# A change to a kernel

A Trainium2 kernel in raw Bass for eight cores. Each change is traced through the code before it is run; then its result is given, and at the end why.

## The inputs

From the reference program:

~~~python
kernel_name = 'mk_perceiver_d1_seqx_r4_0a1b65'
~~~

The reference program's inputs, by name, type and shape, before any split over the cores:

~~~text
x: float32 [8, 64, 256]
ctx_1024: float32 [8, 1601, 256]
L0_xattn_Wq: float32 [256, 256]
L0_xattn_Wk: float32 [256, 256]
L0_xattn_Wv: float32 [256, 256]
L0_xattn_gru_wih: float32 [768, 256]
L0_xattn_gru_whh: float32 [768, 256]
L0_xattn_gru_bih: float32 [768]
L0_xattn_gru_bhh: float32 [768]
L0_xattn_slot_norm_w: float32 [256]
L0_xattn_input_norm_w: float32 [256]
L0_attn_Wq: float32 [256, 1024]
L0_attn_Wkv: float32 [256, 2048]
L0_attn_Wout: float32 [1024, 256]
L0_attn_b_out: float32 [256]
L0_attn_pos_emb: float32 [64, 64]
L0_ffn_gate_w: float32 [256, 8]
L0_ffn_gate_up_w: float32 [8, 256, 1024]
L0_ffn_down_w: float32 [8, 512, 256]
~~~

## The kernel

This version passes the check below. Parts that the changes do not touch are left out, as marked.

~~~python
from contextlib import ExitStack
import numpy as np
import concourse.bass as bass
from concourse import mybir
ALU = mybir.AluOpType
ACT = mybir.ActivationFunctionType
AX_X = mybir.AxisListType.X
F32 = mybir.dt.float32
F16 = mybir.dt.float16
I16 = mybir.dt.int16
P = 128
WS = 64.0
MAGIC = 12582912.0
FAR = 1e9
HIGH = ((0, 0), (1, 0))
LOW = ((0, 1),)
PASSES = HIGH + LOW
ITERS = 3
BITS = (32, 16, 8, 4, 2)
ALL_BITS = sum(BITS)
def perceiver_program(nc, d, shapes):
    N, D, M, H, DH, E, F = shapes
    C = D // P
    MT = M // P + 1
    MR = MT - 1
    TAIL = M - MR * P
    EMPTY = (TAIL + 31) // 32 * 32
    G = 3 * D
    GC = G // P
# ... lines 30 to 36 stand in the diff
            return ctx.enter_context(nc.sbuf_tensor(name, shape, dt))
        def sem(name):
            return ctx.enter_context(nc.semaphore(name))
        bank = ctx.enter_context(nc.psum_tensor("bank", [P, 8, 512], F32))
# ... lines 41 to 59 left out
        GU, DN = 2 * F * C, F // P * D
        arena1 = sb("arena1", [P, 2 * (GU + DN)])
        X = arena1[:, 0:MT * C * (P + 1)].rearrange("p (t c n) -> p t c n", t=MT, c=C)
        sizes2 = dict(XT16=MT * P * C, wqk=4 * D, wv=C * D, wihT=C * G, whhT=C * G, A16=C * D, wih16=C * G,
                      whh16=C * G)
        arena2 = sb("arena2", [P, sum(sizes2.values())])
        at, base = {}, 0
# ... lines 67 to 69 left out
        XT16 = at["XT16"].bitcast(F16).rearrange("p (a c m) -> p a c m", a=2, c=C)
# ... lines 71 to 77 left out
        A32 = sb("A32", [P, C, D])
        cols = sb("cols", [P, 2 * C + 2 * GC])
        iw_row = sb("iw_row", [P, D])
# ... lines 81 to 83 left out
        ms = sb("ms", [P, MT])
        ms_eps = sb("ms_eps", [P, MT])
        rinv = sb("rinv", [P, MT])
        h32 = sb("h32", [P, ITERS + 1, C * N])
        h_ws = sb("h_ws", [P, C * N])
        h16 = sb("h16", [P, ITERS + 1, 2, C, N], F16)
# ... lines 90 to 103 stand in the diff
        rz = sb("rz", [P, 2 * C, N])
        cand = sb("cand", [P, C * N])
        new = sb("new", [P, C * N])
        keep = sb("keep", [P, C * N])
        mix = sb("mix", [P, C * N])
        zh = sb("zh", [P, C * N])
        g1 = sb("g1", [P, C * N])
# ... lines 111 to 118 stand in the diff
        kT = sb("kT", [P, KC, N])
        pos_tab = sb("pos_tab", [P, N])
        restart = sb("restart", [P, KC, N])
        one_down = sb("one_down", [P, KC, N + 1])
        gu_early = sb("gu_early", [P, LATE, C, C, 2, FH])
        dn_early = sb("dn_early", [P, LATE, F // P, C, P])
        flat_of = [aqk32[:].rearrange("p w c n -> p (w c n)"), arena1[:], arena1[:, GU + DN:],
                   aqk16[:].bitcast(F32).rearrange("p w a c n -> p (w a c n)")]
# ... lines 127 to 134 left out
        def over(words, dt=F32):
            nonlocal base
            part = arena2[:, base:base + words]
            base += words
            return part if dt == F32 else part.bitcast(dt)
# ... lines 140 to 171 left out
        in_x, in_const, in_wqk, in_cols, in_iw, in_wv, in_wih, in_whh = (
            sem(n) for n in ("in_x", "in_const", "in_wqk", "in_cols", "in_iw", "in_wv", "in_wih", "in_whh"))
        in_X = [sem(f"in_X{k}") for k in range(3)]
        in_aqk, in_av, in_wo, in_pos, in_bo, in_gw = (
            sem(n) for n in ("in_aqk", "in_av", "in_wo", "in_pos", "in_bo", "in_gw"))
        in_ex = [sem(f"in_ex{e}") for e in range(E)]
# ... lines 178 to 186 stand in the diff
            sim_full gate_tanh gate_made pads_made tab_made moved picked up_done down_part cope_added
            logit_done p_exp p_done aT_full aT_done
            o_full y_full x3T_done logits_full e2_in e2_out
            up_full th_done sg_done hid_done hT_full hT_done down_done y_done mask_made step""".split()
# ... lines 191 to 200 stand in the diff
         logit_done, p_exp, p_done, aT_full,
         aT_done, o_full, y_full, x3T_done, logits_full, e2_in, e2_out,
# ... lines 203 to 216 stand in the diff
        QP, KP = ([bank[:, 2 * w + g, 0:HN] for g in range(2)] for w in range(2))
        SIM = [bank[:, 4 + g, 0:HN].rearrange("p (t n) -> p t n", n=N) for g in range(2)]
        EP = [bank[:, 6 + g, 0:HN].rearrange("p (t n) -> p t n", n=N) for g in range(2)]
        VP = bank[:, 0, :]
        AT = [bank[:, 2 + g, 0:2 * P] for g in range(2)]
        O = [[bank[:, b, 0:HN // 2] for b in pair] for pair in ((0, 1), (5, 6))]
        Y = bank[:, 4, 0:P]
        UPS = 3
# ... lines 225 to 234 stand in the diff
               for g, (t0, t1) in enumerate(pairs)]
        block = ctx.enter_context(nc.Block())
# ... lines 237 to 242 stand in the diff
            sp.wait_ge(tail_clear, 1)
            sp.dma_start(X[0:TAIL, MR, :, 0:P], d["ctx_tail"]).then_inc(in_X[2], 16)
            sp.dma_start(at["wv"], d["wv"]).then_inc(in_wv, 16)
            sp.dma_start(at["wihT"], d["wihT"]).then_inc(in_wih, 16)
            sp.dma_start(at["whhT"], d["whhT"]).then_inc(in_whh, 16)
            sp.dma_start(aqk32[:], d["aqk"]).then_inc(in_aqk, 16)
            sp.dma_start(av[:], d["av"]).then_inc(in_av, 16)
            sp.dma_start(pos_tab[:], d["pos"]).then_inc(in_pos, 16)
            for h in range(C):
                sp.dma_start(bo[h * N:(h + 1) * N, :], d["bo"][h].broadcast_to([N, P])).then_inc(in_bo, 16)
            sp.dma_start(gw[:], d["gw"]).then_inc(in_gw, 16)
            sp.dma_start(wo[:], d["wo"]).then_inc(in_wo, 16)
            for e in range(E):
                if e == LATE:
                    sp.wait_ge(aw_lo, 2 * C)
                elif e == LATE + 1:
                    sp.wait_ge(h_ready, ITERS + 1)
                elif e == LATE + 3:
                    sp.wait_ge(k_proj, 2)
                sp.dma_start(gu_of(e), d["gu"][e]).then_inc(in_ex[e], 16)
                sp.dma_start(dn_of(e), d["dn"][e]).then_inc(in_ex[e], 16)
            sp.wait_ge(y_done, 1)
            sp.dma_start(d["out"], y_out[:]).then_inc(stored, 16)
            sp.wait_ge(stored, 16)
        @block.gpsimd
        def _(pool):
# ... lines 269 to 276 stand in the diff
            pool.memset(restart[:], -FAR).then_inc(pool_made, 1)
            pool.wait_ge(pool_made, 4)
            pool.memset(one_down[:, :, 0:1], -FAR).then_inc(pool_made, 1)
# ... lines 280 to 284 left out
            def low_weights(k):
                w, c = divmod(k, C)
                pool.wait_ge(aw_hi, k + 1)
# ... lines 288 to 314 stand in the diff
                        low_weights(k)
            ln_scale(1)
            ln_scale(2)
        @block.scalar
# ... lines 319 to 325 stand in the diff
                act.activation(XT16[:, 0, :, t0 * P:t1 * P], XTP[g], ACT.Copy).then_inc(XT_hi, 1)
            def square_rows(t0, t1):
                for t in range(t0, t1):
                    ins = act.activation(junk[:, t].rearrange("p (c n) -> p c n", c=C), X[:, t, :, 0:P], ACT.Square,
                                         accum_out=ms[:, t:t + 1])
                ins.then_inc(ssq_act, 1)
            for c in range(C):
                act.wait_ge(A_scaled, c + 1)
                act.activation(A16[:, 0, c], A32[:, c], ACT.Copy).then_inc(A_hi, 1)
            def high_hh(c):
                act.wait_ge(in_whh, 16)
                act.activation(whh16[:, 0, c], whhT[:, c], ACT.Copy, scale=WS).then_inc(hh_hi, 1)
            def high_ih(c):
                act.wait_ge(ih_full, c + 1)
                act.wait_ge(iw_scaled, 2)
                act.activation(wih16[:, 0, c, 0:512], FOLD[c][0], ACT.Copy, scale=iw_ws[:, c:c + 1])
                act.activation(wih16[:, 0, c, 512:G], FOLD[c][1], ACT.Copy,
                               scale=iw_ws[:, c:c + 1]).then_inc(ih_hi, 1)
# ... lines 344 to 355 stand in the diff
                act.activation(aqk32[:, w, c], aqk32[:, w, c], ACT.Copy, scale=WS).then_inc(aw_scaled, 1)
                act.wait_ge(aw_scaled, k + 1)
                act.activation(aqk16[:, w, 0, c], aqk32[:, w, c], ACT.Copy).then_inc(aw_hi, 1)
# ... lines 359 to 383 stand in the diff
                    t0, t1 = parts[k]
                    act.wait_ge(shifted, 2 * s + k + 1)
                    act.activation(e32[:, t0:t1], e32[:, t0:t1], ACT.Exp,
                                   scale=float(D) ** -0.5).then_inc(exp_done, 1)
                    if s == 0 and k == 0:
# ... lines 389 to 395 stand in the diff
                    for c in range(1, C):
                        high_ih(c)
                    for c in range(C):
# ... lines 399 to 401 left out
                act.wait_ge(uT_full, s + 1)
                act.activation(u16[:, 0], T, ACT.Copy).then_inc(u_hi, 1)
                act.wait_ge(r_full, s + 1)
                act.activation(rz[:, 0:C], R.rearrange("p (c n) -> p c n", n=N), ACT.Tanh,
                               scale=0.5 / WS).then_inc(r_tanh, 1)
                act.wait_ge(z_full, s + 1)
                act.activation(rz[:, C:2 * C], Z.rearrange("p (c n) -> p c n", n=N), ACT.Tanh,
                               scale=0.5 / WS).then_inc(z_tanh, 1)
                act.wait_ge(n_sum, s + 1)
                act.activation(new[:], cand[:], ACT.Tanh, scale=1.0 / WS).then_inc(n_tanh, 1)
            act.wait_ge(ln_turned, 2)
            act.activation(xT16[:, 0], T, ACT.Copy).then_inc(x_split_hi, 1)
            for g in range(2):
                act.wait_ge(q_proj, g + 1)
                act.activation(qT[:, hv[g]], QP[g].rearrange("p (t n) -> p t n", n=N), ACT.Copy,
                               scale=1.0 / WS).then_inc(q_taken, 1)
            def half_gates(g):
                act.wait_ge(sim_full, g + 1)
                act.activation(gate[:, hv[g]], SIM[g], ACT.Tanh, scale=0.5).then_inc(gate_tanh, 1)
            def both_tables(g):
                act.activation(tab[:, 0, hv[g], 0:N], EP[g], ACT.Copy)
                act.activation(tab[:, 1, hv[g], 0:N], EP[g], ACT.Copy).then_inc(tab_made, 1)
# ... lines 424 to 427 left out
            act.activation(gate[:, hv[1]], gate[:, hv[1]], ACT.Copy, bias=-0.5, scale=0.5).then_inc(gate_made, 1)
            both_tables(1)
            def move(g, i):
                cur, first = i % 2, BITS[i]
                act.wait_ge(picked, 2 * i + g + 1)
                act.activation(tab[:, 1 - cur, hv[g], first:], tab[:, cur, hv[g], first:], ACT.Copy).then_inc(moved, 1)
# ... lines 434 to 436 left out
            act.activation(v32, VP, ACT.Copy).then_inc(v_taken, 1)
# ... lines 438 to 441 left out
            for t in range(HT4):
                ins = act.activation(lg[:, t], SIM[0][:, t], ACT.Exp, bias=hmax[:, t:t + 1], accum_out=hsum[:, t:t + 1])
            ins.then_inc(p_exp, 1)
            act.wait_ge(logit_done, 2)
            act.activation(lg[:, HT4:], lg[:, HT4:], ACT.Exp).then_inc(p_exp, 1)
            def take_turned(g):
                act.wait_ge(aT_full, g + 1)
                act.activation(aT[:, 2 * g:2 * g + 2], AT[g].rearrange("p (u n) -> p u n", u=2), ACT.Copy).then_inc(aT_done, 1)
            def take_heads(g):
                act.wait_ge(o_full, g + 1)
                act.activation(oT[:, 0, 2 * g:2 * g + 2], O[g][0].rearrange("p (u n) -> p u n", n=N),
                               ACT.Copy).then_inc(heads_done[g], 1)
# ... lines 454 to 458 left out
            act.activation(x3T, T, ACT.Copy).then_inc(x3T_done, 1)
            def take_hidden(e):
                act.wait_ge(hT_full, e + 1)
                act.activation(hidT[:, e % 2].rearrange("p c n -> p (c n)"), HT[e % 2], ACT.Copy).then_inc(hT_done, 1)
            for e in range(E):
# ... lines 464 to 466 left out
                act.activation(th[:, e % 2], UP[e % UPS][:, 0:FH], ACT.Tanh, scale=0.5).then_inc(th_done, 1)
                if e == 0:
                    act.wait_ge(e2_in, 1)
                    act.activation(top[:, 3:4], top[:, 2:3], ACT.Exp).then_inc(e2_out, 1)
# ... lines 471 to 475 left out
        def _(pe):
            def split(out, stat, mov, first, last, passes=PASSES):
                todo = [(c, a, b) for a, b in passes for c in range(C)]
                for i, (c, a, b) in enumerate(todo):
                    ins = pe.matmul(out, stat(a, c), mov(b, c), start=(first and i == 0),
                                    stop=(last and i == len(todo) - 1))
                return ins
            def idle(b, n):
                for _ in range(n):
                    pe.matmul(bank[:, b, :], idle16[:, 0:P], idle16[:], start=True, stop=True)
# ... lines 486 to 488 left out
            def ln_turn(n):
                pe.wait_ge(ln_done, n + 1)
                pe.transpose(T, xn[:], ident).then_inc(ln_turned, 1)
            pe.wait_ge(idle_made, 1)
            idle(2, 9)
# ... lines 494 to 496 left out
            for c in range(C):
                for o in range(C):
                    last = pe.matmul(bank[:, c, 0:D], wqk[:, 0, o, c * P:(c + 1) * P], wqk[:, 1, o],
                                     start=(o == 0), stop=(o == C - 1))
                last.then_inc(A_full, 1)
            ln_turn(0)
# ... lines 503 to 509 stand in the diff
                                         start=(o == 0), stop=(o == C - 1))
                last.then_inc(ih_full, 1)
            def query(s, passes, ready):
                pe.wait_ge(ready, s + 1)
                if s == 0:
                    pe.wait_ge(A_lo, C)
                for e in range(C):
                    last = split(Q[:, e * N:(e + 1) * N], lambda a, c: A16[:, a, c, e * P:(e + 1) * P],
                                 lambda b, c: h16[:, s, b, c], passes is HIGH and e == 0,
                                 passes is LOW and e == C - 1, passes)
                if passes is LOW:
# ... lines 521 to 527 stand in the diff
                    for t in range(t0, t1):
                        last = pe.transpose(XTP[g][:, c, (t - t0) * P:(t - t0 + 1) * P], X[:, t, c, 0:P], ident)
                last.then_inc(XT_full, 1)
            def state_squares(s):
                pe.wait_ge(hsq_done, s + 1)
                for c in range(C):
                    last = pe.matmul(HMS, hsq[:, c * N:(c + 1) * N], ones[:, 0:1], start=(c == 0), stop=(c == C - 1))
                last.then_inc(ms_full, 1)
            def spread_scale(s):
# ... lines 537 to 553 stand in the diff
                out, to, b0, wide = GATES[gate]
                if s == 0:
                    pe.wait_ge(ident16_done, 1)
                    pe.wait_ge(b_lo, 1)
                    pe.wait_ge(in_whh, 16)
                    pe.wait_ge(h_ws_done, 1)
                else:
                    pe.wait_ge(hh_lo, C)
                for part in range(2):
                    pe.matmul(out.rearrange("p (c n) -> p c n", n=N), ident16[:],
                              bias16[:, part, b0:b0 + wide].unsqueeze(2).broadcast_to([P, wide, N]),
                              start=(part == 0), stop=False)
                for g in range(C):
# ... lines 567 to 571 left out
                    else:
                        split(to[:, g * N:(g + 1) * N], lambda a, c: whh16[:, a, c, col:col + P],
                              lambda b, c: h16[:, s, b, c], False, False)
            def gates_of_update(s):
                def share(out, g0, passes, last):
                    for g in range(C):
                        col = (g0 + g) * P
                        ins = split(out[:, g * N:(g + 1) * N], lambda a, c: wih16[:, a, c, col:col + P],
                                    lambda b, c: u16[:, b, c * N:(c + 1) * N], False, last and g == C - 1, passes)
                    return ins
                pe.wait_ge(u_hi, s + 1)
                share(R, 0, HIGH, False)
                pe.wait_ge(u_lo, s + 1)
                share(R, 0, LOW, True).then_inc(r_full, 1)
                share(NX, 2 * C, PASSES, True).then_inc(n_full, 1)
                if s == 0:
                    gate_of_state(s, 1)
                share(Z, C, PASSES, True).then_inc(z_full, 1)
            def update(s):
# ... lines 591 to 629 stand in the diff
                    gate_of_state(s, 0)
                else:
                    idle(0, 4)
                pe.wait_ge(upd_done, s + 1)
                pe.transpose(T, upd[:], ident).then_inc(uT_full, 1)
# ... lines 635 to 637 left out
                else:
                    idle(0, 2)
                gates_of_update(s)
                idle(0, 6)
            pe.wait_ge(h_ready, ITERS + 1)
            pe.transpose(T, h32[:, ITERS], ident).then_inc(h_turned, 1)
            idle(0, 4)
            ln_means(1)
            idle(0, 7)
            ln_turn(1)
            idle(0, 3)
            pe.wait_ge(x_split_hi, 1)
            pe.wait_ge(x_split_lo, 1)
            pe.wait_ge(aw_lo, 2 * C)
            def project(w, out, g, done):
                for i, t in enumerate(range(g * HT4, (g + 1) * HT4)):
                    last = split(out[g][:, i * N:(i + 1) * N], lambda a, c: aqk16[:, w, a, c, t * P:(t + 1) * P],
# ... lines 655 to 681 left out
            idle(3, 22)
            pe.wait_ge(picked, 7)
            idle(3, 6)
            def into_scores(g, part, last=False):
# ... lines 686 to 710 left out
            def attend_heads(g):
                pe.wait_ge(aT_done, g + 1)
                for u in range(2):
                    for h in range(2):
                        for r in range(2):
                            rows, out = slice(r * N, (r + 1) * N), slice(h * DH, (h + 1) * DH)
                            first = ((2 * g + u) * 2 + h) * DH
# ... lines 718 to 766 left out
            for c in range(C):
                for h in range(C):
                    last = pe.matmul(bank[h * N:(h + 1) * N, 6, 128:128 + E], x3T[:, c * N:(c + 1) * N], gw[:, c],
# ... lines 770 to 781 left out
        def _(dve):
            steps = [0]
            def link(ins):
                steps[0] += 1
                ins.then_inc(step, 1)
# ... lines 787 to 790 left out
            def ln_apply(n, src):
                dve.wait_ge(ln_sums, n + 1)
                dve.tensor_tensor(ln_md[:, n, 0:1], ln_mv[:, n, 0:1], LN[:, 0:1], ALU.subtract)
# ... lines 794 to 798 left out
                dve.tensor_scalar(xn[:], src, ln_md[:, n, 1:2], ln_r[:, n:n + 1], ALU.subtract,
# ... lines 800 to 805 left out
            dve.wait_ge(in_iw, 16)
            dve.tensor_scalar(iw_row[:], iw_row[:], WS, None, ALU.mult).then_inc(iw_scaled, 1)
            dve.wait_ge(in_cols, 16)
            dve.tensor_scalar(iw_ws[:], cols[:, C:2 * C], WS, None, ALU.mult).then_inc(iw_scaled, 1)
            dve.wait_ge(iw_scaled, 2)
            for c in range(C):
                dve.wait_ge(A_full, c + 1)
                dve.scalar_tensor_tensor(A32[:, c], bank[:, c, 0:D], cols[:, c:c + 1], iw_row[:], ALU.mult,
                                         ALU.mult).then_inc(A_scaled, 1)
            dve.wait_ge(ln_turned, 1)
            dve.tensor_copy(h32[:, 0], T).then_inc(h_ready, 1)
            dve.tensor_scalar(h_ws[:], T, WS, None, ALU.mult).then_inc(h_ws_done, 1)
            dve.tensor_copy(h16[:, 0, 0].rearrange("p c n -> p (c n)"), T).then_inc(h16_hi, 1)
            dve.wait_ge(h_ready, 1)
            dve.wait_ge(h16_hi, 1)
            dve.tensor_tensor(h16[:, 0, 1].rearrange("p c n -> p (c n)"), h32[:, 0],
                              h16[:, 0, 0].rearrange("p c n -> p (c n)"), ALU.subtract).then_inc(h16_lo, 1)
# ... lines 823 to 910 stand in the diff
                dve.tensor_scalar(upd[:], U[:, 0:P], rden[:], None, ALU.mult).then_inc(upd_done, 1)
                dve.wait_ge(u_hi, s + 1)
                dve.tensor_tensor(u16[:, 1], T, u16[:, 0], ALU.subtract).then_inc(u_lo, 1)
            def new_state(s):
# ... lines 915 to 924 left out
                dve.scalar_tensor_tensor(h32[:, s + 1], zh[:], 0.5, mix[:], ALU.mult, ALU.add).then_inc(h_ready, 1)
                if s + 1 < ITERS:
                    flat = "p c n -> p (c n)"
                    dve.scalar_tensor_tensor(h16[:, s + 1, 0].rearrange(flat), zh[:], 0.5, mix[:], ALU.mult,
                                             ALU.add).then_inc(h16_hi, 1)
                    dve.wait_ge(h_ready, s + 2)
                    dve.wait_ge(h16_hi, s + 2)
                    dve.tensor_tensor(h16[:, s + 1, 1].rearrange(flat), h32[:, s + 1],
                                      h16[:, s + 1, 0].rearrange(flat), ALU.subtract).then_inc(h16_lo, 1)
            def biases():
# ... lines 935 to 938 left out
                link(dve.tensor_scalar(bias16[:, 0], bias32[:], WS, None, ALU.mult))
                dve.scalar_tensor_tensor(bias16[:, 1], bias32[:], WS, bias16[:, 0], ALU.mult, ALU.subtract).then_inc(b_lo, 1)
            def low_state_weights(c):
                dve.wait_ge(hh_hi, c + 1)
                dve.scalar_tensor_tensor(whh16[:, 1, c], whhT[:, c], WS, whh16[:, 0, c], ALU.mult,
                                         ALU.subtract).then_inc(hh_lo, 1)
            def low_context(g):
                t0, t1 = pairs[g]
                dve.wait_ge(XT_hi, g + 1)
# ... lines 948 to 979 stand in the diff
                        dve.wait_ge(ih_hi, c + 1)
                        dve.scalar_tensor_tensor(wih16[:, 1, c, 0:512], FOLD[c][0], iw_ws[:, c:c + 1],
                                                 wih16[:, 0, c, 0:512], ALU.mult, ALU.subtract)
                        dve.scalar_tensor_tensor(wih16[:, 1, c, 512:G], FOLD[c][1], iw_ws[:, c:c + 1],
                                                 wih16[:, 0, c, 512:G], ALU.mult, ALU.subtract).then_inc(ih_lo, 1)
                take_update(s)
                if s == 0:
                    low_state_weights(0)
                new_state(s)
            dve.wait_ge(h_turned, 1)
            link(dve.tensor_tensor(x1[:], x_in[:], T, ALU.add))
# ... lines 991 to 995 left out
            dve.tensor_tensor(xT16[:, 1], T, xT16[:, 0], ALU.subtract).then_inc(x_split_lo, 1)
            dve.tensor_copy(xT32, T).then_inc(xT32_done, 1)
            for g in range(2):
                dve.wait_ge(k_proj, g + 1)
                dve.tensor_scalar(kT[:, hv[g]], KP[g].rearrange("p (t n) -> p t n", n=N), DH ** -0.5 / WS, None,
# ... lines 1001 to 1103 left out
            dve.tensor_tensor(lg[:, hv[1]], SIM[1], spread_heads(hmax, 1), ALU.subtract).then_inc(logit_done, 1)
# ... lines 1105 to 1127 left out
            dve.tensor_tensor(top[:, 2:3], top[:, 1:2], top[:, 0:1], ALU.subtract).then_inc(e2_in, 1)
# ... lines 1129 to 1149 left out
def kernel(x, ctx_1024, L0_xattn_Wq, L0_xattn_Wk, L0_xattn_Wv, L0_xattn_gru_wih, L0_xattn_gru_whh, L0_xattn_gru_bih,
# ... lines 1151 to 1154 left out
    B, N, D = x.shape
    M = ctx_1024.shape[1]
    DH = L0_attn_pos_emb.shape[0]
    HD = L0_attn_Wq.shape[1]
    H = HD // DH
    E, F = L0_ffn_gate_up_w.shape[0], L0_ffn_down_w.shape[1]
    C, MR, KC, FH = D // P, M // P, HD // P, F // (D // P)
# ... lines 1162 to 1211 left out
~~~

## The check

Each version is built for the chip and then run in the instruction-level simulator with its race detector on. The run must end, and the outputs must be finite and agree with the reference within bounds. A version can fail by a data race, a semaphore race, a deadlock, NaN or inf, wrong values, a read of memory that it has not written, or a refusal by the build. The simulator fills memory that was never written with NaN and refuses most reads of bytes that still belong to an earlier tile. The race detector takes semaphore waits and drains, with what follows from them, as order. Queue order serves between TensorE's matmuls and transposes, except in the row-tile case below; on another engine it does not order a compute instruction's write after an earlier compute instruction's read, whatever the distance. It also counts as data races, when nothing orders them, two engines on one PSUM bank and 32-partition quadrant, reads included; two matmuls from different row tiles of one tiling mode into one bank and quadrant; and two Pool instructions in which different Q7 cores both read or both write the same 16 partitions, the cores being counted from each operand's start partition. A wait on an engine's compute instruction covers its earlier compute instructions. Most reads of SBUF or PSUM bytes last written under another tensor's name are refused, padding included.

## Change 1, to the kernel above

~~~diff
--- before.py
+++ after.py
@@ -30,7 +30,6 @@
     KC = H * DH // P
     TA = 512 // N
     FH = F // C
-    ST = 2
     LATE = 4
     with ExitStack() as ctx:
         def sb(name, shape, dt=F32):
@@ -90,14 +89,12 @@
         hsq = sb("hsq", [P, C * N])
         hms = sb("hms", [P, 1])
         hr = sb("hr", [P, 1])
-        rb = sb("rb", [P, N])
+        q32 = sb("q32", [P, C * N])
         q16 = sb("q16", [P, 2, C * N], F16)
-        rr = sb("rr", [P, MT, N])
         e32 = sb("e32", [P, MT, N])
         mx = sb("mx", [P, MT])
         shift = sb("shift", [P, MT])
         sm = sb("sm", [P, MT])
-        rw = sb("rw", [P, MT])
         rden = sb("rden", [P, 1])
         upd = sb("upd", [P, P])
         u16 = sb("u16", [P, 2, C * N], F16)
@@ -111,8 +108,6 @@
         aqk32 = sb("aqk32", [P, 2, C, H * DH])
         aqk16 = sb("aqk16", [P, 2, 2, C, H * DH], F16)
         junk = aqk16[:].rearrange("p w a c n -> p (w a c n)")[:, 0:MT * D].rearrange("p (t n) -> p t n", t=MT)
-        sq = aqk16[:].bitcast(F32).rearrange("p w a c n -> p (w a c n)")[:, MT * D // 2:][:, 0:ST * D].rearrange(
-            "p (t c n) -> p t c n", t=ST, c=C)
         av = sb("av", [P, C, 2, H * DH // 2])
         wo = sb("wo", [P, KC, C, P])
         bo = sb("bo", [P, P])
@@ -178,9 +173,9 @@
         stored = sem("stored")
         names = """pool_made tail_clear ident16_done ln_agg ln_sums ln_var_done ln_r_done ln_done ln_turned
             A_full A_scaled A_hi A_lo ih_full ih_hi ih_lo hh_hi hh_lo b_lo iw_scaled
-            idle_made XT_full XT_hi XT_lo ssq_act sq_done ssq_dve ssq_eps rinv_ready rms_done aw_scaled aw_hi aw_lo
-            h_ready h16_hi h16_lo hsq_done ms_full ms_read hr_ready rb_full rb_ready
-            q_full q_hi q_lo sc_full rr_done rr_late sc_read peaked shifted shift_done exp_done summed inverted weighed
+            idle_made xn_dve xn_pool XT_full XT_hi XT_lo ssq_act ssq_eps rinv_ready aw_scaled aw_hi aw_lo
+            h_ready h16_hi h16_lo hsq_done ms_full ms_read hr_ready rb_full
+            q_full q_done q_hi q_lo sc_full peaked shifted shift_done exp_done summed inverted
             a_done h_ws_done U_full upd_done uT_full u_hi u_lo
             r_full n_full z_full r_tanh z_tanh n_sum n_tanh
             h_turned x1b_done x_split_hi x_split_lo xT32_done q_proj k_proj v_proj q_taken k_taken v_taken
@@ -191,10 +186,10 @@
         S = {n: sem(n) for n in names}
         (pool_made, tail_clear, ident16_done, ln_agg, ln_sums, ln_var_done, ln_r_done, ln_done, ln_turned,
          A_full, A_scaled, A_hi, A_lo, ih_full, ih_hi, ih_lo, hh_hi, hh_lo, b_lo, iw_scaled,
-         idle_made, XT_full, XT_hi, XT_lo, ssq_act, sq_done, ssq_dve, ssq_eps, rinv_ready, rms_done, aw_scaled, aw_hi, aw_lo,
-         h_ready, h16_hi, h16_lo, hsq_done, ms_full, ms_read, hr_ready, rb_full, rb_ready,
-         q_full, q_hi, q_lo, sc_full, rr_done, rr_late, sc_read, peaked, shifted, shift_done, exp_done, summed, inverted,
-         weighed, a_done, h_ws_done, U_full, upd_done, uT_full, u_hi, u_lo,
+         idle_made, xn_dve, xn_pool, XT_full, XT_hi, XT_lo, ssq_act, ssq_eps, rinv_ready, aw_scaled, aw_hi, aw_lo,
+         h_ready, h16_hi, h16_lo, hsq_done, ms_full, ms_read, hr_ready, rb_full,
+         q_full, q_done, q_hi, q_lo, sc_full, peaked, shifted, shift_done, exp_done, summed, inverted,
+         a_done, h_ws_done, U_full, upd_done, uT_full, u_hi, u_lo,
          r_full, n_full, z_full, r_tanh, z_tanh, n_sum, n_tanh,
          h_turned, x1b_done, x_split_hi, x_split_lo, xT32_done, q_proj, k_proj, v_proj, q_taken, k_taken,
          v_taken, sim_full, gate_tanh, gate_made, pads_made, tab_made, moved, picked, up_done, down_part, cope_added,
@@ -203,14 +198,13 @@
          up_full, th_done, sg_done, hid_done, hT_full, hT_done, down_done, y_done, mask_made, step) = (S[n] for n in names)
         heads_done = [sem(f"heads_done{g}") for g in range(2)]
         half_step = [sem(f"half_step{g}") for g in range(2)]
-        SC = bank[:, 0:2, :].rearrange("p b n -> p (b n)")[:, 0:MT * N].rearrange("p (t n) -> p t n", n=N)
         U = bank[:, 2, 0:P + 1]
         R, Z = bank[:, 3, 0:C * N], bank[:, 5, 0:C * N]
         NX, NH = bank[:, 4, 0:C * N], bank[:, 4, C * N:2 * C * N]
-        T, Q = bank[:, 6, 0:P], bank[:, 6, P:P + C * N]
-        FOLD = ((bank[:, 6, :], bank[:, 7, 512 - (G - 512):]), (bank[:, 4, :], bank[:, 5, 0:G - 512]))
+        T, Q = bank[:, 6, 0:P], bank[:, 2, 256:256 + C * N]
+        FOLD = ((bank[:, 6, :], bank[:, 0, 512 - (G - 512):]), (bank[:, 4, :], bank[:, 5, 0:G - 512]))
         LN = bank[:, 7, 0:2]
-        HMS, RB = bank[0:N, 7, 8:9], bank[:, 7, 64:64 + N]
+        HMS, RB = bank[0:N, 6, 256:257], bank[:, 6, 320:320 + N]
         HT4 = KC // 2
         HN = HT4 * N
         hv = [slice(g * HT4, (g + 1) * HT4) for g in range(2)]
@@ -225,10 +219,8 @@
         UP = [bank[:, k, :] for k in range(UPS)]
         HT = [bank[:, 3 + k, 0:C * P] for k in range(2)]
         OUT = bank[:, 5, 0:P]
-        SPREAD_AT = 4
-        halves = ((0, TA), (TA, MT))
         parts = ((0, TA // 2), (TA // 2, TA), (TA, MT))
-        EARLY = 3
+        SC = [bank[:, b, 0:(t1 - t0) * N].rearrange("p (t n) -> p t n", n=N) for b, (t0, t1) in zip((0, 1, 7), parts)]
         pairs = [(t0, min(t0 + 2, MT)) for t0 in range(0, MT, 2)]
         loads = ((0, TA // 2), (TA // 2, TA), (TA, MR))
         XTP = [bank[:, 3 + g % 3, 0:C * (t1 - t0) * P].rearrange("p (c n) -> p c n", c=C)
@@ -237,6 +229,7 @@
         @block.sync
         def _(sp):
             sp.dma_start(x_in[:], d["x"]).then_inc(in_x, 16)
+            sp.dma_start(iw_row[:], d["iw_row"].broadcast_to([P, D])).then_inc(in_iw, 16)
             sp.dma_start(const[:], d["const"]).then_inc(in_const, 16)
             for k, (t0, t1) in enumerate(loads):
                 sp.dma_start(X[:, t0:t1, :, 0:P], d["ctx_main"][:, t0:t1]).then_inc(in_X[k], 16)
@@ -269,8 +262,11 @@
             pool.memset(idle16[:], 0.0).then_inc(idle_made, 1)
             pool.memset(X[:, MR], 0.0).then_inc(tail_clear, 1)
             pool.wait_ge(tail_clear, 1)
-            pool.memset(X[EMPTY:EMPTY + 1, MR, :, P:P + 1], 1e-6 * N * 1e-6 ** 0.5).then_inc(tail_clear, 1)
+            pool.memset(X[EMPTY:EMPTY + 1, MR, :, P:P + 1], 1e-6 * N).then_inc(tail_clear, 1)
             pool.wait_ge(tail_clear, 2)
+            pool.memset(X[0:TAIL, MR, :, P:P + 1], 1.0).then_inc(tail_clear, 1)
+            pool.wait_ge(tail_clear, 3)
+            pool.memset(X[:, 0:MR, :, P:P + 1], 1.0).then_inc(tail_clear, 1)
             pool.memset(minus_half[:], -0.5).then_inc(pool_made, 1)
             pool.memset(ones[:], 1.0).then_inc(pool_made, 1)
             pool.memset(one_down[:], -1.0).then_inc(pool_made, 1)
@@ -288,27 +284,26 @@
                 pool.tensor_tensor(aqk16[:, w, 1, c], aqk32[:, w, c], aqk16[:, w, 0, c],
                                    ALU.subtract).then_inc(aw_lo, 1)
             def row_norms(k):
-                t0, t1 = halves[k]
+                t0, t1 = parts[k]
                 pool.wait_ge(ssq_eps, k + 1)
                 pool.tensor_tensor(rinv[:, t0:t1], ms_eps[:, t0:t1], minus_half[:, t0:t1], ALU.pow).then_inc(rinv_ready, 1)
             ln_scale(0)
             for c in range(C):
                 pool.wait_ge(A_hi, c + 1)
                 pool.tensor_tensor(A16[:, 1, c], A32[:, c], A16[:, 0, c], ALU.subtract).then_inc(A_lo, 1)
-            pool.wait_ge(in_X[2], 32)
-            for t in range(MT - ST, MT):
-                pool.tensor_tensor(sq[:, t - MT + ST], X[:, t, :, 0:P], X[:, t, :, 0:P], ALU.mult).then_inc(sq_done, 1)
+            def normal_pair(k):
+                t0 = parts[k][0] + 2
+                pool.wait_ge(rinv_ready, k + 1)
+                pool.tensor_tensor(X[:, t0:t0 + 2, :, 0:P], X[:, t0:t0 + 2, :, 0:P],
+                                   rinv[:, t0:t0 + 2].unsqueeze(2).unsqueeze(3).broadcast_to([P, 2, C, P]),
+                                   ALU.mult).then_inc(xn_pool, 1)
             for s in range(ITERS):
                 pool.wait_ge(ms_read, s + 1)
                 pool.tensor_tensor(hr[0:N], hms[0:N], minus_half[0:N, 0:1], ALU.pow).then_inc(hr_ready, 1)
                 if s == 0:
-                    row_norms(0)
-                    row_norms(1)
-                t0, t1 = parts[2]
-                pool.wait_ge(rinv_ready, 2)
-                pool.wait_ge(rb_ready, s + 1)
-                pool.tensor_tensor(rr[:, t0:t1], rinv[:, t0:t1].unsqueeze(2).broadcast_to([P, t1 - t0, N]),
-                                   rb[:].unsqueeze(1).broadcast_to([P, t1 - t0, N]), ALU.mult).then_inc(rr_late, 1)
+                    for k in range(3):
+                        row_norms(k)
+                        normal_pair(k)
                 if s:
                     pool.wait_ge(a_done, 3 * s + 3)
                     for k in range((s - 1) * C, s * C):
@@ -319,7 +314,6 @@
         def _(act):
             act.dma_start(cols[:], d["cols"]).then_inc(in_cols, 16)
             act.dma_start(at["wqk"], d["wqk"]).then_inc(in_wqk, 16)
-            act.dma_start(iw_row[:], d["iw_row"].broadcast_to([P, D])).then_inc(in_iw, 16)
             def high_context(g):
                 t0, t1 = pairs[g]
                 act.wait_ge(XT_full, g + 1)
@@ -344,12 +338,6 @@
             def square_state(s):
                 act.wait_ge(h_ready, s + 1)
                 act.activation(hsq[:], h32[:, s], ACT.Square, scale=float(D) ** -0.5).then_inc(hsq_done, 1)
-            def high_query(s):
-                act.wait_ge(q_full, s + 1)
-                act.activation(q16[:, 0], Q, ACT.Copy, scale=1.0 / WS).then_inc(q_hi, 1)
-            def take_rb(s):
-                act.wait_ge(rb_full, s + 1)
-                act.activation(rb[:], RB, ACT.Copy).then_inc(rb_ready, 1)
             def scale_weights(k):
                 w, c = divmod(k, C)
                 act.wait_ge(in_aqk, 16)
@@ -359,25 +347,15 @@
             for s in range(ITERS):
                 square_state(s)
                 if s == 0:
-                    act.wait_ge(in_X[0], 16)
+                    for k in range(2):
+                        act.wait_ge(in_X[k], 16)
+                        square_rows(*parts[k])
                     high_context(0)
-                    square_rows(0, 2)
                     high_context(1)
-                    square_rows(2, TA // 2)
-                    high_context(2)
-                high_query(s)
-                if s == 0:
-                    act.wait_ge(in_X[1], 16)
-                    square_rows(TA // 2, TA // 2 + 2)
-                    high_context(EARLY)
-                    square_rows(TA // 2 + 2, TA)
-                take_rb(s)
-                if s == 0:
                     act.wait_ge(in_X[2], 32)
-                    for g in range(EARLY + 1, len(pairs)):
+                    square_rows(*parts[2])
+                    for g in range(2, len(pairs)):
                         high_context(g)
-                        t = TA + g - EARLY - 1
-                        square_rows(t, t + 1)
                 else:
                     scale_weights((s - 1) * C)
                 for k in range(2):
@@ -389,7 +367,7 @@
                         high_ih(0)
                 act.wait_ge(shift_done, s + 1)
                 for t in range(*parts[2]):
-                    ins = act.activation(e32[:, t], e32[:, t], ACT.Exp, scale=float(D) ** -0.5,
+                    ins = act.activation(e32[:, t], SC[2][:, t - TA], ACT.Exp, scale=float(D) ** -0.5,
                                          bias=shift[:, t:t + 1], accum_out=sm[:, t:t + 1])
                 ins.then_inc(exp_done, 1)
                 if s == 0:
@@ -503,7 +481,7 @@
             def fold_values(e):
                 pe.wait_ge(in_wv, 16)
                 pe.wait_ge(in_wih, 16)
-                pe.wait_ge(rb_ready, 1)
+                pe.wait_ge(shifted, 1)
                 for out, g0, g1 in ((FOLD[e][0], 0, 512), (FOLD[e][1], 512, G)):
                     for o in range(C):
                         last = pe.matmul(out, wv[:, o, e * P:(e + 1) * P], wihT[:, o, g0:g1],
@@ -521,7 +499,7 @@
                     last.then_inc(q_full, 1)
             def turn_context(g):
                 t0, t1 = pairs[g]
-                pe.wait_ge(in_X[min(t0 // (TA // 2), 2)], 16 if t0 < TA else 32)
+                pe.wait_ge((xn_dve, xn_pool)[g % 2 if g < 6 else 0], (1, 1, 2, 2, 3, 3, 4)[g])
                 if g > 2:
                     pe.wait_ge(XT_lo, g - 2)
                 for c in range(C):
@@ -537,17 +515,15 @@
                 pe.wait_ge(hr_ready, s + 1)
                 pe.matmul(RB, hr[0:N].broadcast_to([N, P]), ident[0:N, 0:N], start=True, stop=True).then_inc(rb_full, 1)
             def scores(s, k):
-                t0, t1 = halves[k]
-                if s == 0:
-                    pe.wait_ge(XT_lo, (TA // 2, len(pairs))[k])
+                t0, t1 = parts[k]
+                if s == 0:
+                    pe.wait_ge(XT_lo, (2, 4, len(pairs))[k])
                 for passes, ready in ((HIGH, q_hi), (LOW, q_lo)):
                     pe.wait_ge(ready, s + 1)
                     for t in range(t0, t1):
-                        last = split(SC[:, t], lambda a, c: XT16[:, a, c, t * P:(t + 1) * P],
+                        last = split(SC[k][:, t - t0], lambda a, c: XT16[:, a, c, t * P:(t + 1) * P],
                                      lambda b, c: q16[:, b, c * N:(c + 1) * N], passes is HIGH and t == t0,
                                      passes is LOW and t == t1 - 1, passes)
-                        if s and k == 0 and passes is HIGH and t == SPREAD_AT:
-                            spread_scale(s)
                 last.then_inc(sc_full, 1)
             GATES = ((R, R, 0, C), (Z, Z, C, C), (bank[:, 4, 0:2 * C * N], NH, 2 * C, 2 * C))
             def gate_of_state(s, gate):
@@ -591,39 +567,36 @@
                 for k, (t0, t1) in enumerate(parts):
                     pe.wait_ge(a_done, 3 * s + k + 1)
                     if s == 0 and k == 0:
-                        pe.wait_ge(rms_done, 1)
-                        pe.wait_ge(tail_clear, 2)
+                        pe.wait_ge(tail_clear, 4)
                     for t in range(t0, t1):
                         for c in range(C):
                             last = pe.matmul(U[c * N:(c + 1) * N], e32[:, t], X[:, t, c], start=(t == 0),
                                              stop=(t == MT - 1))
                 last.then_inc(U_full, 1)
             for s in range(ITERS):
-                if s == 0:
-                    for g in range(EARLY):
+                state_squares(s)
+                query(s, HIGH, h16_hi)
+                query(s, LOW, h16_lo)
+                if s:
+                    idle(0, 2)
+                spread_scale(s)
+                if s == 0:
+                    idle(1, 4)
+                    for g in range(4):
                         turn_context(g)
-                if s:
-                    state_squares(s)
-                query(s, HIGH, h16_hi)
-                if s == 0:
-                    state_squares(s)
-                query(s, LOW, h16_lo)
-                if s == 0:
-                    for g in range(EARLY, len(pairs) - 1):
+                    scores(s, 0)
+                    scores(s, 1)
+                    for g in range(4, len(pairs)):
                         turn_context(g)
-                        idle(2, 1)
-                    spread_scale(s)
-                scores(s, 0)
-                if s == 0:
-                    turn_context(len(pairs) - 1)
                     fold_values(0)
-                scores(s, 1)
-                if s == 0:
+                    scores(s, 2)
                     fold_values(1)
                 else:
+                    for k in range(3):
+                        scores(s, k)
                     for gate in range(3):
                         gate_of_state(s, gate)
-                    pe.wait_ge(sc_read, 3 * s + 3)
+                    pe.wait_ge(shifted, 2 * s + 1)
                     idle(0, 8)
                 update(s)
                 if s == 0:
@@ -823,88 +796,63 @@
             def state_scale_start(s):
                 dve.wait_ge(ms_full, s + 1)
                 dve.tensor_scalar(hms[0:N], HMS, 1e-6, None, ALU.add).then_inc(ms_read, 1)
-            def low_query(s):
+            def scale_query(s):
+                dve.wait_ge(q_full, s + 1)
+                dve.wait_ge(rb_full, s + 1)
+                dve.scalar_tensor_tensor(q32[:].rearrange("p (c n) -> p c n", c=C), Q.rearrange("p (c n) -> p c n", c=C),
+                                         1.0 / WS, RB.unsqueeze(1).broadcast_to([P, C, N]), ALU.mult,
+                                         ALU.mult).then_inc(q_done, 1)
+                dve.wait_ge(q_done, s + 1)
+                dve.tensor_copy(q16[:, 0], q32[:]).then_inc(q_hi, 1)
                 dve.wait_ge(q_hi, s + 1)
-                dve.scalar_tensor_tensor(q16[:, 1], Q, 1.0 / WS, q16[:, 0], ALU.mult, ALU.subtract).then_inc(q_lo, 1)
+                dve.tensor_tensor(q16[:, 1], q32[:], q16[:, 0], ALU.subtract).then_inc(q_lo, 1)
             def bc(t):
                 return t.unsqueeze(2).broadcast_to([P, t.shape[1], N])
-            def row_rms():
-                for c in range(C):
-                    dve.tensor_tensor(X[:, 0:MR, c, P], ms_eps[:, 0:MR], rinv[:, 0:MR], ALU.mult)
-                    ins = dve.tensor_tensor(X[0:TAIL, MR, c, P:P + 1], ms_eps[0:TAIL, MR:MT], rinv[0:TAIL, MR:MT],
-                                            ALU.mult)
-                ins.then_inc(rms_done, 1)
-            def both_norms(s):
-                dve.wait_ge(rb_ready, s + 1)
-                if s == 0:
-                    dve.wait_ge(rinv_ready, 1)
-                dve.tensor_tensor(rr[:, 0:TA], bc(rinv[:, 0:TA]), rb[:].unsqueeze(1).broadcast_to([P, TA, N]),
-                                  ALU.mult).then_inc(rr_done, 1)
+            def normal_rows(tiles):
+                for t in tiles:
+                    ins = dve.tensor_scalar(X[:, t, :, 0:P], X[:, t, :, 0:P], rinv[:, t:t + 1], None, ALU.mult)
+                ins.then_inc(xn_dve, 1)
+            def peak(s, n):
+                t0, t1 = parts[n]
+                dve.wait_ge(sc_full, 3 * s + n + 1)
+                dve.reduce_max(mx[:, t0:t1], SC[n], AX_X).then_inc(peaked, 1)
+            def shift_down(s, n):
+                t0, t1 = parts[n]
+                dve.wait_ge(peaked, 3 * s + n + 1)
+                dve.tensor_tensor(e32[:, t0:t1], SC[n], bc(mx[:, t0:t1]), ALU.subtract).then_inc(shifted, 1)
             def softmax(s):
-                first, middle, last = parts
-                def read(part):
-                    t0, t1 = part
-                    dve.tensor_tensor(e32[:, t0:t1], SC[:, t0:t1], rr[:, t0:t1], ALU.mult).then_inc(sc_read, 1)
-                def peak(n, part):
-                    t0, t1 = part
-                    dve.wait_ge(sc_read, 3 * s + n + 1)
-                    dve.reduce_max(mx[:, t0:t1], e32[:, t0:t1], AX_X).then_inc(peaked, 1)
-                def shift_down(n, part):
-                    t0, t1 = part
-                    dve.wait_ge(peaked, 3 * s + n + 1)
-                    dve.tensor_tensor(e32[:, t0:t1], e32[:, t0:t1], bc(mx[:, t0:t1]), ALU.subtract).then_inc(shifted, 1)
-                def total(n, part):
-                    t0, t1 = part
+                def total(n):
+                    t0, t1 = parts[n]
                     dve.wait_ge(exp_done, 3 * s + n + 1)
                     dve.reduce_sum(sm[:, t0:t1], e32[:, t0:t1], AX_X).then_inc(summed, 1)
-                def invert(n, part):
-                    t0, t1 = part
+                def invert(n):
+                    t0, t1 = parts[n]
                     if n < 2:
                         dve.wait_ge(summed, 2 * s + n + 1)
+                    else:
+                        dve.wait_ge(exp_done, 3 * s + 3)
                     dve.reciprocal(sm[:, t0:t1], sm[:, t0:t1]).then_inc(inverted, 1)
-                def weigh(n, part):
-                    t0, t1 = part
+                def attend(n):
+                    t0, t1 = parts[n]
                     dve.wait_ge(inverted, 3 * s + n + 1)
-                    dve.tensor_tensor(rw[:, t0:t1], sm[:, t0:t1], rinv[:, t0:t1], ALU.mult).then_inc(weighed, 1)
-                def attend(n, part):
-                    t0, t1 = part
-                    dve.wait_ge(weighed, 3 * s + n + 1)
-                    dve.tensor_tensor(e32[:, t0:t1], e32[:, t0:t1], bc(rw[:, t0:t1]), ALU.mult).then_inc(a_done, 1)
+                    dve.tensor_tensor(e32[:, t0:t1], e32[:, t0:t1], bc(sm[:, t0:t1]), ALU.mult).then_inc(a_done, 1)
                 if s:
-                    both_norms(s)
-                dve.wait_ge(rr_done, s + 1)
-                dve.wait_ge(sc_full, 2 * s + 1)
-                read(first)
-                read(middle)
-                peak(0, first)
-                peak(1, middle)
-                shift_down(0, first)
-                if s == 0:
-                    dve.wait_ge(ssq_eps, 2)
-                    dve.wait_ge(rinv_ready, 2)
-                    row_rms()
+                    peak(s, 0)
+                    shift_down(s, 0)
+                else:
                     biases()
-                dve.wait_ge(sc_full, 2 * s + 2)
-                dve.wait_ge(rr_late, s + 1)
-                read(last)
-                total(0, first)
-                shift_down(1, middle)
-                invert(0, first)
-                peak(2, last)
-                weigh(0, first)
-                u0, u1 = last
+                peak(s, 1)
+                shift_down(s, 1)
+                peak(s, 2)
+                u0, u1 = parts[2]
                 dve.wait_ge(peaked, 3 * s + 3)
                 dve.tensor_scalar(shift[:, u0:u1], mx[:, u0:u1], -float(D) ** -0.5, None,
                                   ALU.mult).then_inc(shift_done, 1)
-                attend(0, first)
-                total(1, middle)
-                invert(1, middle)
-                weigh(1, middle)
-                attend(1, middle)
-                dve.wait_ge(exp_done, 3 * s + 3)
-                invert(2, last)
-                weigh(2, last)
-                attend(2, last)
+                for n in range(3):
+                    if n < 2:
+                        total(n)
+                    invert(n)
+                    attend(n)
             def take_update(s):
                 dve.wait_ge(U_full, s + 1)
                 link(dve.reciprocal(rden[:], U[:, P:P + 1]))
@@ -948,32 +896,36 @@
                 dve.tensor_tensor(XT16[:, 1, :, t0 * P:t1 * P], XTP[g], XT16[:, 0, :, t0 * P:t1 * P],
                                   ALU.subtract).then_inc(XT_lo, 1)
             def row_scale(k):
-                t0, t1 = halves[k]
-                dve.wait_ge(ssq_act, (4, 7)[k])
-                if k == 1:
-                    dve.wait_ge(ssq_dve, 1)
+                t0, t1 = parts[k]
+                dve.wait_ge(ssq_act, k + 1)
                 dve.tensor_scalar(ms_eps[:, t0:t1], ms[:, t0:t1], 1.0 / D, 1e-6, ALU.mult, ALU.add).then_inc(ssq_eps, 1)
             for s in range(ITERS):
-                if s == 0:
+                state_scale_start(s)
+                if s == 0:
+                    row_scale(0)
+                    dve.wait_ge(rinv_ready, 1)
+                    normal_rows((0, 1))
+                    scale_query(s)
+                    row_scale(1)
                     low_context(0)
-                state_scale_start(s)
-                if s == 0:
-                    for g in range(1, EARLY):
+                    dve.wait_ge(rinv_ready, 2)
+                    normal_rows((4, 5))
+                    low_context(1)
+                    row_scale(2)
+                    low_context(2)
+                    dve.wait_ge(rinv_ready, 3)
+                    normal_rows((8, 9))
+                    normal_rows((12,))
+                    low_context(3)
+                    peak(s, 0)
+                    shift_down(s, 0)
+                    for g in range(4, len(pairs)):
                         low_context(g)
-                low_query(s)
-                if s == 0:
-                    low_context(EARLY)
-                    dve.wait_ge(sq_done, ST)
-                    dve.reduce_sum(ms[:, MT - ST:MT], sq[:, 0:ST].rearrange("p t c n -> p t (c n)"),
-                                   AX_X).then_inc(ssq_dve, 1)
-                    row_scale(0)
-                    for g in range(EARLY + 1, len(pairs)):
-                        low_context(g)
-                    row_scale(1)
-                    both_norms(s)
-                elif s == 1:
-                    for c in range(1, C):
-                        low_state_weights(c)
+                else:
+                    if s == 1:
+                        for c in range(1, C):
+                            low_state_weights(c)
+                    scale_query(s)
                 softmax(s)
                 if s == 0:
                     for c in range(C):
~~~

### Trace

1. Hunks in order.
- ST goes.
- `rb`, `rr`, `rw` and `sq` go, and `q32` comes.
- Semaphores `xn_dve`, `xn_pool` and `q_done` come; the `rb_ready`, `rr_*`, `sc_read`, `weighed`, `sq_done`, `ssq_dve` and `rms_done` group goes.
- PSUM moves: `Q` goes from bank 6 to bank 2 columns 256+, `HMS`/`RB` from bank 7 to bank 6, `FOLD[0][1]` from bank 7 to bank 0, and `SC` becomes banks 0, 1 and 7.
- The `iw_row` load moves to SP.
- Pool writes ones into column P of X and normalizes tile pairs of X.
- ACT squares whole parts and reads `SC[2]` directly.
- PE: new waits in `fold_values` and `turn_context`, three score groups, `state_squares` now first in every trip.
- DVE: `scale_query`, `normal_rows`, direct peaks.

2. Shapes. `h32[:, 0]` takes T, so C*N = 128. With G = 3D and G-512 at most 512, D = 256, C = 2, N = 64 and G = 768 fit. TA = 8, and `normal_rows((12,))` gives MT = 13. Parts are (0,4), (4,8), (8,13), and there are 7 pairs. SC widths are 256, 256 and 320 columns, each within one 512-column bank. Q ends at column 384 and RB ends at column 384, both inside their banks.

3. Normalization and `turn_context`. Do the counts match? g = 0, 2, 4, 6 wait `xn_dve` 1, 2, 3, 4, met by tiles (0,1), (4,5), (8,9) and (12). g = 1, 3, 5 wait `xn_pool` 1, 2, 3, met by tiles 2-3, 6-7 and 10-11. The in-place writes follow ACT's square reads through `ssq_act` → `ssq_eps` → `rinv_ready`. The counts agree and the order is there.

4. Is there a deadlock in trip 0? DVE at `row_scale(1)` needs `ssq_act` 2, and ACT squares parts 0 and 1 before `high_context(0)`, so it arrives. `scale_query` needs `q_full` and `rb_full`, which PE issues before any turn. `row_scale(2)` needs ACT to pass `high_context(1)`, that is turns 0 and 1, which need only `xn_dve` 1 and `xn_pool` 1. Turn 3 waits `XT_lo` 1. `scores(0,0)` waits `XT_lo` 2, and `scores(0,1)` waits 4, which DVE reaches after `normal_rows((12,))` without any score. Turn 4 waits `XT_lo` 2, turn 6 waits 4. DVE's `peak(s, 0)` needs only `sc_full` 1. `fold_values(0)` waits `shifted` 1, which DVE gives before `low_context(4)`. No cycle appears.

5. Column P of X. Pool zeroes tile MR, then writes the EMPTY row, then `X[0:TAIL, MR]`, then `X[:, 0:MR]`, giving `tail_clear` 4. PE's update waits `tail_clear, 4`. The data DMAs touch 0:P only, and the tail DMA waits `tail_clear` 1. Every byte of column P is written before PE reads it.

6. PSUM moves, one bank at a time. Bank 2: query 0 follows the idle matmuls on the same queue; U in `update` starts after `a_done`, and that comes after DVE's `q_done` read of Q. In trip 1 Q is written after `upd_done`, which closes DVE's read of U. Bank 2 is ordered.

7. Bank 0: `fold_values(0)` writes `bank[:, 0, 256:]` after `shifted` 1, so DVE's reads of `SC[0]` have ended. Bank 6 takes `FOLD[0][0]` after the same wait, which also covers DVE's RB read in `scale_query`. In later trips `idle(0, 8)` waits `shifted, 2 * s + 1`. Both are ordered.

8. Bank 7: ACT reads `SC[2]` after `shift_done`, and DVE's `reduce_max` of that bank comes earlier through `peaked`. PE rewrites bank 7 a trip later, behind `a_done`, itself behind `exp_done`. The two readers and the writer are in order.

9. Bank 6 with HMS in it, trip 0. After `ln_turned`, DVE issues three reads of T (bank 6, all partitions): `dve.tensor_copy(h32[:, 0], T).then_inc(h_ready, 1)`, then `dve.tensor_scalar(h_ws[:], T, WS, ...)` with `h_ws_done`, then `dve.tensor_copy(h16[:, 0, 0]..., T)` with `h16_hi`. ACT's `square_state(0)` waits `h_ready, 1`, met after the first alone, and increments `hsq_done`. PE's first act in the loop is `state_squares(0)`: `pe.wait_ge(hsq_done, s + 1)`, then a matmul into `HMS = bank[0:N, 6, 256:257]`. That is bank 6, quadrants 0 and 1.

10. Does another wait put the second and third reads before this matmul? PE's last waits before it are in `ln_turn(0)`, upstream of those reads. The waits on `h16_hi` and `h16_lo` come in `query`, now after `state_squares`. `h_ws_done` is waited only in `gate_of_state`. ACT's earlier waits concern `A_scaled`, before the T reads on DVE. So the chain `h_ready` → `hsq_done` covers only the first read, and nothing orders the `h_ws` and `h16` reads against the PE write. The Trainium skill on PSUM says different columns of one bank × quadrant still collide between engines. In the former layout HMS sat in bank 7 and `query(s, HIGH, h16_hi)` came first.

11. Trips 1 and 2. T's readers there are ACT's `u_hi` copy and DVE's `u_lo` subtract; PE waits `u_lo` in `gates_of_update`, so HMS at the next trip is safe. The fault belongs to trip 0. RB in trip 0 follows `hr_ready` ← `ms_read`, issued on DVE after all T reads.

12. Values: normalized rows times `rb`-scaled queries equal the old score product, and the U weights fall to `1/sm` with normalized X. The denominator column is 1 instead of rms × rinv, and the EMPTY seed scales to match. Nothing wrong shows here.

13. Weighing. The counts and values hold. The missing order between DVE's later reads of T and PE's HMS matmul in bank 6 is present on every schedule as far as waits go, and it occurs at the start of trip 0. The forecast is a data race, a PSUM bank conflict.

Verdict before the run: it fails with a data race (chance of passing: 7 in 100).

### Result

The version was refused by the build.

~~~text
AssertionError: scalar_tensor_tensor: in0 and in1 cannot both be in PSUM; an instruction reads at most one non-scalar input from PSUM (copy one to SBUF first)
  line 1160, in kernel: perceiver_program(nc, dram, (N, D, M, H, DH, E, F))
  line 754, in perceiver_program: @block.vector
  line 908, in _: scale_query(s)
  line 802, in scale_query: dve.scalar_tensor_tensor(q32[:].rearrange("p (c n) -> p c n", c=C), Q.rearrange("p (c n) -> p c n", c=C),
~~~

## Trying a fix

The build refuses `scale_query`: one `scalar_tensor_tensor` takes `Q` (bank 2) and `RB` (bank 6), both non-scalar PSUM inputs; at most one is allowed. Change 1 set this off by dropping `rb` and multiplying directly by `RB`. A repair must pass one operand through SBUF. Scaling `Q` into the existing `q32` and then multiplying by `RB` needs no new tile, and `1.0 / WS` is a power of two, so rounding is unchanged. `q_done` then counts two per trip. The refusal came first, but the race of steps 9 and 10 also stands: `hsq_done` follows only the first read of `T`, while `HMS` now shares bank 6. A wait on `h16_hi` in `state_squares` covers the last such DVE read.

~~~diff
--- before.py
+++ after.py
@@ -509,4 +509,5 @@
             def state_squares(s):
                 pe.wait_ge(hsq_done, s + 1)
+                pe.wait_ge(h16_hi, s + 1)
                 for c in range(C):
                     last = pe.matmul(HMS, hsq[:, c * N:(c + 1) * N], ones[:, 0:1], start=(c == 0), stop=(c == C - 1))
@@ -799,9 +800,10 @@
             def scale_query(s):
                 dve.wait_ge(q_full, s + 1)
+                dve.tensor_scalar(q32[:], Q, 1.0 / WS, None, ALU.mult).then_inc(q_done, 1)
                 dve.wait_ge(rb_full, s + 1)
-                dve.scalar_tensor_tensor(q32[:].rearrange("p (c n) -> p c n", c=C), Q.rearrange("p (c n) -> p c n", c=C),
-                                         1.0 / WS, RB.unsqueeze(1).broadcast_to([P, C, N]), ALU.mult,
-                                         ALU.mult).then_inc(q_done, 1)
-                dve.wait_ge(q_done, s + 1)
+                dve.wait_ge(q_done, 2 * s + 1)
+                dve.tensor_tensor(q32[:].rearrange("p (c n) -> p c n", c=C), q32[:].rearrange("p (c n) -> p c n", c=C),
+                                  RB.unsqueeze(1).broadcast_to([P, C, N]), ALU.mult).then_inc(q_done, 1)
+                dve.wait_ge(q_done, 2 * s + 2)
                 dve.tensor_copy(q16[:, 0], q32[:]).then_inc(q_hi, 1)
                 dve.wait_ge(q_hi, s + 1)
~~~

Each DVE instruction now has one PSUM input, and the waits at 2s+1 and 2s+2 order the two writes and the later reads of `q32`. The `h16_hi` wait adds no cycle, because DVE raises it before it needs `ms_full`, and it reaches 3 by the last trip. The remaining risk is another bank overlap or a refused access pattern in the moved layout that the first refusal hid. Passing is likelier than not. Chance of passing: 77 in 100.

The patched version passed the check.

The pass confirms that the split multiply builds and that the patched version runs clean and within bounds; it was not run on a chip. The patch cures the refusal and gives up the fused multiply. The `h16_hi` wait, which no run tested alone, closes the gap in trip 0 and is more order than trips 1 and 2 need. Issuing `query(s, HIGH, h16_hi)` before `state_squares(s)` in trip 0 would serve as well.

## Why change 1 failed

A Vector instruction may take at most one tensor input from PSUM, and the Trainium skill's PSUM page states the same limit. Pointer scalars do not count, but an operand N wide, broadcast along the free dimensions, is a tensor input. Before the change, ACT's copy into `rb` kept the spread scale in SBUF.

The second fault, read from the waits, falls under another rule: two engines on one bank and quadrant need order even at different columns.

On a chip. The build refuses this version, so no program exists and nothing reaches a chip.

The trace in hindsight. The forecast of a data race was wrong: the build stops at `scale_query` before any race can be looked for. Steps 6 and 7 named its reads of Q in bank 2 and of RB in bank 6, but only to order them against PE's writes; no step set the two side by side as inputs of one instruction. Step 1 listed it and step 4 followed only its waits, `q_full` and `rb_full`. Step 12 checked that the scaled queries give the right product and took the instruction computing them as legal. It also misnames the old denominator column: `row_rms` wrote `ms_eps` times `rinv`, which is the rms itself, and the further factor `rinv` stood in the weight `rw`. The product is 1 either way, so its conclusion is not affected.

The race named in steps 9 and 10 rests on printed lines, but no run shows it alone: the failing version was never simulated, and the patched version already carries the added wait. There, `state_squares` waits for `h16_hi`, which comes from the last of the three T reads in trip 0, so that wait covers all of them.

To carry over. When a change removes a PSUM-to-SBUF copy and lets a Vector instruction read the PSUM operand directly, look up where every tensor input of that instruction lives: at most one may be in PSUM, whichever banks they occupy.
